# A change to a kernel

A Trainium2 kernel in Tile. Each change is traced through the code before it is run; then its result is given, and at the end why.

## The inputs

From the reference program:

~~~python
kernel_name = 'mk_adj_preln_d4_adj_512_9f3484'
~~~

The reference program's inputs, by name, type and shape:

~~~text
x: float32 [3327, 512]
adj: int32 [3327, 3327]
L0_gnn_W: float32 [8, 512, 64]
L0_gnn_a1: float32 [8, 64]
L0_gnn_a2: float32 [8, 64]
L1_gnn_W: float32 [512, 512]
L1_gnn_a_l: float32 [4, 128]
L1_gnn_a_r: float32 [4, 128]
L2_gnn_W: float32 [512, 512]
L2_gnn_a: float32 [1, 8, 128]
L3_gnn_W_self: float32 [512, 512]
L3_gnn_b_self: float32 [512]
L3_gnn_W_nb: float32 [512, 512]
L3_gnn_b_nb: float32 [512]
L3_gnn_W_comb: float32 [1024, 512]
L3_gnn_b_comb: float32 [512]
~~~

## The kernel

This version passes the check below. Parts that the changes do not touch are left out, as marked.

~~~python
from contextlib import ExitStack
import concourse.bass as bass
import concourse.tile as tile
from concourse import mybir
from concourse.masks import make_identity
from concourse._compat import with_exitstack
F32 = mybir.dt.float32
BF16 = mybir.dt.bfloat16
I32 = mybir.dt.int32
U32 = mybir.dt.uint32
FP8 = mybir.dt.float8e4
F32R = mybir.dt.float32r
AF = mybir.ActivationFunctionType
ALU = mybir.AluOpType
AX = mybir.AxisListType
PSUM = bass.MemoryType.PSUM
DRAM = bass.MemoryType.DRAM
P = 128
EPS = 1e-5
SLOPE = 0.2
S_MIN = 1e-35
BIG = 2.0 ** 30
S2_MAX = 30.0
S_CLIP = 40.0
GP_ON_DVE = [(5, 12, 19), tuple(range(18, 26)), (4, 9, 14, 19, 24)]
KIND = "bssvv"
@with_exitstack
def tile_gnn(ctx: ExitStack, tc: tile.TileContext, x, adj, W0, a01, W1, al, ar, W2, a2,
             Ws, bs, Wn, bn, Wc, bc, out):
    nc = tc.nc
    N, D = x.shape
    NT = (N + P - 1) // P
    KC = D // P
    main = ctx.enter_context(ExitStack())
    def pn(t):
        return min(P, N - t * P)
    PER = 4
    chunks = [(t, min(PER, NT - t)) for t in range(0, NT, PER)]
    where = {t0 + k: (c, k) for c, (t0, n) in enumerate(chunks) for k in range(n)}
    JG = [(0, 6), (6, 6), (12, 6), (18, 4), (22, 4)]
    JM = max(n for _, n in JG)
    jwhere = {j0 + i: (g, i) for g, (j0, n) in enumerate(JG) for i in range(n)}
    heads = [8, 4, 8]
    WMAX = PER * P
    const = main.enter_context(tc.tile_pool(name="const", bufs=1))
    dram = main.enter_context(tc.tile_pool(name="scratch", bufs=1, space=DRAM))
    ps = main.enter_context(tc.tile_pool(name="ps", bufs=2, space=PSUM))
    accs = main.enter_context(tc.tile_pool(name="accs", bufs=4, space=PSUM))
    ident = const.tile([P, P], F32, name="ident")
    make_identity(nc, ident)
    identb = const.tile([P, P], BF16, name="identb")
    nc.vector.tensor_copy(identb, ident)
    negI = const.tile([P, P], F32, name="negI")
    nc.vector.tensor_scalar(negI, ident, -1.0, None, op0=ALU.mult)
    ones_row = const.tile([16, P], F32, name="ones_row")
    nc.vector.memset(ones_row, 1.0)
    neghalf = const.tile([P, 1], F32, name="neghalf")
    nc.vector.memset(neghalf, -0.5)
    deg2 = const.tile([P, NT], F32, name="deg2")
    nc.vector.memset(deg2, 2.0)
    rdeg2 = const.tile([P, NT], F32, name="rdeg2")
    bias = const.tile([P, D], F32, name="bias")
    dg1 = const.tile([P, NT, P], FP8, name="dg1")
    flagf = const.tile([1, 1], F32, name="flagf")
    nc.vector.memset(flagf, 0.0)
    A_BUFS = [7, 6, 8]
    xs = [x] + [[dram.tile([n * P, D], F32, name=f"x{l}_{c}") for c, (_, n) in enumerate(chunks)]
                for l in range(1, 4)]
    maskd = [[dram.tile([P, nt, nj, P], FP8, name=f"mask_{c}_{g}") for g, (_, nj) in enumerate(JG)]
             for c, (_, nt) in enumerate(chunks)]
    s1d = [[dram.tile([H, nt, P], F32, name=f"s1_{l}_{c}") for c, (_, nt) in enumerate(chunks)]
           for l, H in enumerate(heads)]
    def dims(l):
        H = heads[l]
        DA = D // H + 1
        AO = -(-(3 * DA + 1) // 8) * 8 if l != 1 else 3 * DA + 1
        return H, DA, AO, 2 * AO
    abd = []
    for l in range(3):
        H, DA, AO, HW = dims(l)
        if l == 1:
            abd.append([dram.tile([H, 2, P, nj, AO], BF16, name=f"ab{l}_{g}") if KIND[g] == "b" else
                        dram.tile([H, 2, P, nj, 2 * DA], F32, name=f"ab{l}_{g}") for g, (_, nj) in enumerate(JG)])
        else:
            abd.append([dram.tile([H, P, nj, HW], BF16, name=f"ab{l}_{g}") for g, (_, nj) in enumerate(JG)])
    y1d = [dram.tile([n * P, D], F32, name=f"y1_{c}") for c, (_, n) in enumerate(chunks)]
    y2d = [dram.tile([P, nj, 2, D], F32, name=f"y2_{g}") for g, (_, nj) in enumerate(JG)]
    Xd = [dram.tile([D, D], F32, name=f"X{i}") for i in range(2)]
    def x_rows(l, t):
        if l == 0:
            return x[t * P:t * P + pn(t), :]
        c, k = where[t]
        return xs[l][c][k * P:k * P + pn(t), :]
    mk = main.enter_context(tc.tile_pool(name="mk", bufs=6))
    work = main.enter_context(ExitStack())
    pre = work.enter_context(tc.tile_pool(name="pre", bufs=2))
    def transposed(src, pool, name, bufs=2, behind=None):
        tp = ps.tile([P, KC, P], F32, name="tp", bufs=2)
        for k in range(KC):
            tr = nc.tensor.transpose(tp[:, k, :], src[:, k * P:(k + 1) * P], ident)
            if k == 0 and behind:
                after(tr, behind)
        dst = pool.tile([P, KC, P], F32, name=name, bufs=bufs)
        copied.append(nc.scalar.copy(dst, tp).ins.name)
        return dst
    def after(inst, name):
        tc.add_manual_dep(inst.ins, name, mybir.DependencyInfo(mybir.DependencyClass.NoSync,
                                                               mybir.DependencyReason.SCHED_ONLY))
    def move(eng, to, src, n):
        m = n - n % 16
        ld = eng.dma_start(to[:m], src[:m])
        return [ld] if m == n else [ld, eng.dma_start(to[m:n], src[m:n])]
# ... lines 113 to 117 left out
    WW = D // 2 + 8
    def load_comb(i):
        wc = pre.tile([P, KC, 2 * WW], F32, name="w")
        wc = wc[:, :, :D]
        ld = nc.sync.dma_start(wc, Wc[i * D:(i + 1) * D, :].rearrange("(c p) o -> p c o", p=P))
        after(ld, stored["gate"])
        return wc
    class Fusion:
        def __init__(self, i, wc):
            self.i, self.wc, self.w = i, wc, {}
            self.w_src, self.b_src = ((Ws, bs), (Wn, bn))[i]
        def load(self, k, behind):
            self.w[k] = pre.tile([P, D], F32, name="xt")
            after(nc.gpsimd.dma_start(self.w[k], self.w_src[k * P:(k + 1) * P, :]), behind)
        def block(self, k, behind):
            w = self.w.pop(k)
            wT = transposed(w, pre, "hT", 2, behind)
            pw = ps.tile([P, D], F32, name="mm")
            for m in range(KC):
                nc.tensor.matmul(pw, wT[:, m, :], self.wc[:, m, :], start=(m == 0), stop=(m == KC - 1))
            nc.scalar.copy(w, pw)
            nc.gpsimd.dma_start(Xd[self.i][k * P:(k + 1) * P, :], w)
        def load_biases(self):
            if self.i == 0:
                after(nc.gpsimd.dma_start(bias, bc.partition_broadcast(P)), stored["gate"])
            self.b = pre.tile([P, KC], F32, name="bv", bufs=1)
            with nc.allow_non_contiguous_dma(reason="512 values"):
                after(nc.gpsimd.dma_start(self.b, self.b_src.rearrange("(c p) -> p c", p=P)), stored["gate"])
        def biases(self, behind):
            pb = ps.tile([P, D], F32, name="mm")
            for m in range(KC):
                mm = nc.tensor.matmul(pb, self.b[:, m:m + 1].to_broadcast([P, P]), self.wc[:, m, :],
                                      start=(m == 0), stop=(m == KC - 1))
                if m == 0:
                    after(mm, behind)
            nc.vector.tensor_add(bias, bias, pb)
    def mask_steps(pool, t, g):
# ... lines 155 to 159 left out
        def load():
            at = q["at"] = pool.tile([P, JM * P], BF16, name="at", bufs=4)
            if n < P:
                nc.vector.memset(at, 0.0)
            elif w < nj * P:
                nc.vector.memset(at[:, w:nj * P], 0.0)
            ld = nc.gpsimd.dma_start(at[:n, :w], adj[t * P:t * P + n, j0 * P:j0 * P + w])
            after(ld, gone[-1] if gone else stored[NT - 1] if c else relus[-3])
        def turn():
            at = q["at"]
            if c == 0:
                tp = q["tp"] = ps.tile([P, 8, P], BF16, name="tp", bufs=2)
                for j in range(nj):
                    nc.tensor.transpose(tp[:, j, :], at[:, j * P:(j + 1) * P], identb)
                compare()
            else:
                tp = q["tp"] = mp.tile([P, JM, P], BF16, name="tr", bufs=5)
                tr = nc.sync.dma_start(tp[:, :nj], at[:, :nj * P], transpose=True)
                after(tr, gone[-1] if gone else stored[NT - 1])
        def compare():
            tp = q["tp"]
            st = masks0[g][:, k] if c == 0 else pool.tile([P, JM, P], FP8, name="st", bufs=4)[:, :nj]
# ... lines 182 to 184 left out
            if j0 <= t < j0 + nj:
                d = pool.tile([P, P], BF16, name="d", bufs=1)
# ... lines 187 to 193 left out
        def store():
            nc.sync.dma_start(maskd[c][g][:, k], q["st"])
            hooks.done += 1
        return (load, turn) if c == 0 else (load, lambda: None, turn, lambda: None, compare, store)
    def mask_view(c, g):
        nt, nj = chunks[c][1], JG[g][1]
        m = mk.tile([P, PER * JM * P], FP8, name="m")
        return m[:, :nt * nj * P].rearrange("p (k j i) -> p k j i", k=nt, j=nj)
# ... lines 202 to 215 left out
    def set_loops(loops, behind=None):
        for to, d in loops:
            cp = nc.gpsimd.tensor_copy(to, d)
            if behind:
                after(cp, behind)
    class Layer:
        pass
    DH = D // 8
    a_srcs = [a01, (al, ar), (a2[0, :, :DH], a2[0, :, DH:])]
    def open_layer(l):
        L = Layer()
        L.l = l
        L.to_store = []
        if l == 3:
            L.w = []
            for i in range(2):
                w = pre.tile([P, KC, 2 * WW], F32, name="w")[:, :, :D]
# ... lines 233 to 235 left out
        H = heads[l]
        DK = D // H
        H2 = H // 2
        w = pre.tile([P, KC, 2 * WW], F32, name="w")[:, :, :2 * (D // 2 + H)]
        L.w = w.rearrange("p c (f o) -> p c f o", f=2)
        av = []
        for i in range(2):
            av.append(pre.tile([P, 2, H2, DK], F32, name="h"))
# ... lines 244 to 247 left out
        for k in range(KC):
            for f in range(2):
# ... lines 250 to 253 left out
                else:
                    W = (W1, W2)[l - 1]
# ... lines 256 to 258 left out
        def fold(i, k):
            pr = pre.tile([P, 2, H2, DK], F32, name="e" if l or i else "AB", bufs=1)
            m = (nc.gpsimd if l == 0 and i else nc.vector).tensor_mul(
                pr, L.w[:, k, :, :D // 2].rearrange("p f (g o) -> p f g o", g=H2), av[i])
            if gone or i:
                after(m, gone[-1] if gone else relus[1])
            nc.vector.tensor_reduce(L.w[:, k, :, D // 2 + i * H2:D // 2 + (i + 1) * H2], pr, AX.X, ALU.add)
        hooks.small = [lambda i=i, k=k: fold(i, k) for k in range(KC) for i in range(2)]
        L.ks2 = pre.tile([P, NT, H], F32, name="ks2")
        L.ns2 = pre.tile([P, NT, H], F32, name="ns2")
        L.s12 = pre.tile([P, 2, NT, H], F32, name="s12", bufs=1)
        nc.vector.memset(L.s12, 0.0)
        return L
    def norm(xt, pool, behind=None):
        st = pre.tile([P, 6], F32, name="st", bufs=4)
        bn = nc.vector.bn_stats(st, xt)
        if behind:
            after(bn, behind)
        mv = pre.tile([P, 4], F32, name="mv", bufs=4)
        stats.append(nc.vector.bn_aggr(mv[:, 0:2], st).ins.name)
        nc.gpsimd.tensor_scalar(mv[:, 2:3], mv[:, 1:2], EPS, None, op0=ALU.add)
        nc.gpsimd.tensor_tensor(mv[:, 2:3], mv[:, 2:3], neghalf, ALU.pow)
        nc.gpsimd.tensor_scalar(mv[:, 3:4], mv[:, 0:1], mv[:, 2:3], -1.0, op0=ALU.mult, op1=ALU.mult)
        return mv
    def normed(xt, mv, pool, behind=None):
        h = pool.tile([P, D], F32, name="h", bufs=2)
        act = nc.scalar.activation(h, xt, AF.Relu, bias=mv[:, 3:4], scale=mv[:, 2:3])
        if behind:
            after(act, behind)
        relus.append(act.ins.name)
        return h
    def high(v):
        b = v.bitcast(BF16)
        names = "abcd"[:len(v.shape) - 1]
        return b.rearrange(f"p {' '.join(names[:-1])} ({names[-1]} two) -> p {' '.join(names)} two", two=2)[..., 1]
    def pieces(L, t, AB, pool, first, behind=None):
        l = L.l
        g, jj = jwhere[t]
        H, DA, AO, HW = dims(l)
        o, two = (t % 2, 2) if first else (0, 1)
        if o == 0:
            L.pt = pool.tile([P, H, 2, two, AO] if l == 1 else [P, H, two, HW], BF16, name="pt", bufs=3 if first else 2)
        pt = L.pt
        def dst(s, a):
            if l == 1:
                return pt[:, :, a, o, s * DA:(s + 1) * DA]
            return pt[:, :, o, a * AO + s * DA:a * AO + (s + 1) * DA]
        r = pool.tile([P, 2, H, DA], F32, name="r", bufs=2 if first else 1)
# ... lines 307 to 331 left out
    def products(L, pws, hT, o, e):
        for f, pw in enumerate(pws):
            for k in range(KC):
                mm = nc.tensor.matmul(pw[:, o:e], hT[:, k, :], L.w[:, k, f, o:e], start=(k == 0), stop=(k == KC - 1))
                if o and k == 0:
                    after(mm, L.mm)
                L.mm = mm.ins.name
    def projected(L, t, hT, first, pws=None):
        l, n = L.l, pn(t)
        H, DA, AO, HW = dims(l)
        H2 = H // 2
        full = D // 2 + H
        if pws:
            products(L, pws, hT, D // 2, full)
        else:
            pws = [(accs if first else ps).tile([P, full], F32, name="acc" if first else "mm") for f in range(2)]
            products(L, pws, hT, 0, D // 2 if first and t < 2 else full)
            if first and t < 2:
                return pws
        for f, pw in enumerate(pws):
            nc.vector.tensor_scalar(L.s12[:n, :, t, f * H2:(f + 1) * H2],
                                    pw[:n, D // 2:].rearrange("p (i h) -> p i h", i=2), -S_CLIP, S_CLIP,
                                    op0=ALU.max, op1=ALU.min)
        return pws
    def scaled(L, t, pws, pool, first, behind=None):
        H, DA, AO, HW = dims(L.l)
        DK, H2 = DA - 1, H // 2
        s2 = L.s12[:, 1, t, :]
        AB = pool.tile([P, 2, H, DA], F32, name="AB", bufs=2 if first else 1)
        ex = nc.scalar.activation(AB[:, 0, :, DK], s2, AF.Exp)
        if behind:
            after(ex, behind)
        ex = nc.scalar.activation(AB[:, 1, :, DK], s2, AF.Exp, scale=SLOPE)
        if behind:
            after(ex, behind)
        for f in range(2):
            hs = slice(f * H2, (f + 1) * H2)
            nc.vector.tensor_mul(AB[:, :, hs, :DK],
                                 pws[f][:, None, :D // 2].rearrange("p a (h d) -> p a h d", h=H2).to_broadcast([P, 2, H2, DK]),
                                 AB[:, :, hs, DK:DA].to_broadcast([P, 2, H2, DK]))
        return AB
    def parts(L, t, AB, pool, first, behind=None):
        l = L.l
        g, jj = jwhere[t]
        H, DA, AO, HW = dims(l)
        H2 = H // 2
        if l == 1 and KIND[g] != "b":
            for f in range(2):
                hs = slice(f * H2, (f + 1) * H2)
                pt = pool.tile([P, H2, 2, 2, DA], F32R, name="pt", bufs=2)
                v = pt.rearrange("p h a s d -> p s a h d")
                cp = nc.scalar.copy(v[:, 0], AB[:, :, hs])
                if behind:
                    after(cp, behind)
                nc.vector.tensor_sub(v[:, 1], AB[:, :, hs], v[:, 0].bitcast(F32))
                L.to_store.append((abd[l][g][hs, :, :, jj, :].rearrange("h a p w -> p h a w"),
                                   pt.rearrange("p h a s d -> p h a (s d)").bitcast(F32)))
        else:
            pieces(L, t, AB, pool, first, behind)
        if t == JG[g][0] + JG[g][1] - 1:
            js = slice(JG[g][0], t + 1)
            nc.vector.tensor_scalar(L.ks2[:, js], L.s12[:, 1, js, :], BIG, None, op0=ALU.mult)
            nc.vector.tensor_scalar(L.ns2[:, js], L.s12[:, 1, js, :], -1.0, None, op0=ALU.mult)
    def project_last(L, t, hT, i, behind=None):
        n = pn(t)
        c, kk = where[t]
        g, jj = jwhere[t]
        pw = ps.tile([P, D], F32, name="mm")
        for k in range(KC):
            mm = nc.tensor.matmul(pw, hT[:, k, :], L.w[i][:, k, :], start=(k == 0), stop=(k == KC - 1))
            if k == 0 and behind:
                after(mm, behind)
        L.mm = mm.ins.name
        if i == 0:
            def add():
                y = pre.tile([P, D], F32, name="AB", bufs=1)
                sm = nc.vector.tensor_add(y, pw, bias)
                if behind:
                    after(sm, stats[-chunks[-1][1]])
                move(nc.sync, y1d[c][kk * P:kk * P + n, :], y, n)
            if behind:
                return add
            add()
        else:
            pt = pre.tile([P, 2, D], F32R, name="pt")
            nc.scalar.copy(pt[:, 0], pw)
            nc.vector.tensor_sub(pt[:, 1], pw, pt[:, 0].bitcast(F32))
            nc.sync.dma_start(y2d[g][:, jj], pt.bitcast(F32))
    def send_s1(L, t, pool, first):
        c, k = where[t]
        t0, nt = chunks[c]
        if k + 1 < nt:
            return
        H = heads[L.l]
        tps = ps.tile([PER * H, P], F32, name="mm" if first else "tp", bufs=2)
        nc.tensor.transpose(tps[:nt * H], L.s12[:, 0, t0:t0 + nt, :].rearrange("p t h -> p (t h)"), ident)
        s1t = pool.tile([PER * 8, P], F32, name="s1t", bufs=2)
        nc.scalar.copy(s1t[:nt * H], tps[:nt * H])
        (nc.sync if first else nc.gpsimd).dma_start(s1d[L.l][c].rearrange("h t p -> t h p"), s1t[:nt * H])
    def node_stages(L, t, get_x, pool, first=False):
        q = {}
        late = L.l == 3 and t >= NT - 4
        def behind():
            return gone[-1] if gone else None
        def statistics():
            q["mv"] = norm(q["x"], pool, relus[-2] if first and t > 1 else behind())
        def relu():
            q["h"] = normed(q["x"], q["mv"], pool, copied[-1] if t == NT - 1 and not first else behind())
        def turn():
            b = L.mm if t == NT - 1 and not first else behind()
            q["hT"] = transposed(q["h"], mp, "A", A_BUFS[2], b) if late else transposed(q["h"], pool, "hT", 2, b)
        def own():
            if late:
                left.append(lambda: project_last(L, t, q["hT"], 0, gone[-1]))
            else:
                project_last(L, t, q["hT"], 0)
        def send():
            for to, pt in L.to_store:
                nc.sync.dma_start(to, pt)
            L.to_store = []
            send_s1(L, t, pool, first)
        if first:
            stages = [lambda: (q.update(x=get_x()), statistics(), relu(), get_x(7 if t else 2)), turn,
                      lambda: parts(L, t, scaled(L, t, projected(L, t, q["hT"], first, q.get("pws")), pool, first), pool,
                                    first), send]
            if t > 1:
                stages.insert(2, lambda: None)
            if t == 0:
                stages.insert(2, lambda: q.update(pws=projected(L, t, q["hT"], first)))
            elif t == 1:
                stages[1] = lambda: (turn(), q.update(pws=projected(L, t, q["hT"], first)))
            return stages
        stages = [lambda: q.update(x=get_x()), statistics, relu, turn]
        if L.l == 3:
            return stages + [lambda: project_last(L, t, q["hT"], 1), own]
        return stages + [lambda: q.update(pw=projected(L, t, q["hT"], first)),
                         lambda: q.update(AB=scaled(L, t, q["pw"], pool, first, behind())),
                         lambda: parts(L, t, q["AB"], pool, first, behind()), send]
    def close_terms(L):
        l = L.l
        H = heads[l]
        s2v = L.s12[:, 1].rearrange("p t h -> p h t")
        ex = pre.tile([P, 2 * H], F32, name="ex", bufs=1)
        nc.vector.tensor_reduce(ex[:, :H], s2v, AX.X, ALU.max)
        nc.vector.tensor_reduce(ex[:, H:], s2v, AX.X, ALU.min)
        nc.vector.tensor_scalar(ex[:, H:], ex[:, H:], -1.0, None, op0=ALU.mult)
        tp = ps.tile([2 * H, P], F32, name="tp", bufs=2)
        nc.tensor.transpose(tp, ex, ident)
        m = pre.tile([16, 1], F32, name="mx", bufs=1)
        nc.vector.tensor_reduce(m[:2 * H], tp, AX.X, ALU.max)
        dgm = pre.tile([16, 16], F32, name="dgm", bufs=1)
        nc.vector.tensor_scalar(dgm[:2 * H, :2 * H], ident[:2 * H, :2 * H], m[:2 * H], None, op0=ALU.mult)
        pM = ps.tile([P, 2 * H], F32, name="mm")
        nc.tensor.matmul(pM, ones_row[:2 * H, :], dgm[:2 * H, :2 * H], start=True, stop=True)
        M = pre.tile([P, 2 * H], F32, name="M", bufs=1)
        nc.vector.tensor_copy(M, pM)
        fl = pre.tile([1, 1], F32, name="fl", bufs=1)
        nc.vector.tensor_reduce(fl, M[0:1, :], AX.X, ALU.max)
        nc.vector.tensor_scalar(fl, fl, S2_MAX, None, op0=ALU.is_gt)
        nc.vector.tensor_max(flagf, flagf, fl)
        L.c = pre.tile([P, NT, 2, H], F32, name="cpm")
        Mb = M[:, None, :H].to_broadcast([P, NT, H])
        s1v = L.s12[:, 0]
        uv = pre.tile([P, D], F32, name="e", bufs=1)
        u, v = [uv[:, o:o + NT * H].rearrange("p (t h) -> p t h", h=H) for o in (0, D // 2)]
        nc.vector.tensor_scalar(u, Mb, SLOPE, None, op0=ALU.mult)
        nc.vector.tensor_scalar(v, s1v, 1.0 - SLOPE, None, op0=ALU.mult)
        nc.vector.tensor_sub(L.c[:, :, 0, :], v, u)
        nc.vector.scalar_tensor_tensor(L.c[:, :, 0, :], Mb, -1.0, L.c[:, :, 0, :], op0=ALU.mult, op1=ALU.min)
        nc.vector.tensor_add(v, v, Mb)
        nc.vector.tensor_max(v, v, u)
        nc.vector.tensor_scalar(L.c[:, :, 1, :], v, -1.0, None, op0=ALU.mult)
        nc.scalar.activation(L.c, L.c, AF.Exp)
    class Hooks:
        def __init__(self):
            self.masks, self.tiles, self.flying, self.small, self.done = [], [], [], [], 0
        def run(self, every, n, masks=1, steps=1):
            for st in list(self.flying):
                for _ in range(min(steps, len(st))):
                    st.pop(0)()
                if not st:
                    self.flying.remove(st)
            if self.small:
                self.small.pop(0)()
            if self.tiles and n % every == 0:
                st = self.tiles.pop(0)
                st.pop(0)()
                self.flying.append(st)
            for _ in range(masks):
                if self.masks:
                    self.masks.pop(0)()
        def drain(self):
            while self.tiles or self.flying:
                self.run(1, 0, 0)
    def real(a, g, ks, th):
        nj = JG[g][1]
        k0, k1 = ks[0], ks[-1] + 1
        t = mp.tile([P, 2, nj, P], F32R, name="ts" if KIND[g] == "s" else "tv", bufs=3 if KIND[g] == "s" else 2)
        (nc.scalar.copy if KIND[g] == "s" else nc.vector.tensor_copy)(t[:, :k1 - k0, :nj], th[a][g][:, k0:k1])
        return t
    ahead = {}
    early = {}
    def pieces_tile(L, pool, g):
        nj = JG[g][1]
        HW = dims(L.l)[3]
        if L.l == 0 and nj == 4 and gone:
            tl = mp.tile([P, nj * HW], BF16, name="abx", bufs=4)
        else:
            tl = pool.tile([P, JM * HW], BF16, name="ab", bufs=6 if L.l == 0 else 7)
        return tl[:, :nj * HW].rearrange("p (j w) -> p j w", j=nj)
    def matrices(L, nt, h, g, s1v, mask, pt, gt):
        l = L.l
        j0, nj = JG[g]
        gv, pv = [t[:, :nt * nj * P].rearrange("p (k j i) -> p k j i", k=nt, j=nj) for t in (gt, pt)]
        gu, pu = [t[:, :nt * nj * P].bitcast(U32) for t in (gt, pt)]
        mu = mask.rearrange("p k j i -> p (k j i)").bitcast(U32)
        def compare(jj):
            j = j0 + jj
            if j in GP_ON_DVE[l]:
                nc.vector.tensor_scalar(gv[:, :, jj, :], s1v, L.ns2[:, j, h:h + 1], 2.0,
                                        op0=ALU.is_gt, op1=ALU.mult, saturate=False)
            else:
                nc.scalar.activation(gv[:, :, jj, :], s1v, AF.Relu, bias=L.ks2[:, j, h:h + 1], scale=BIG,
                                     saturate=False)
        def split():
            nc.vector.tensor_tensor(pu, gu, mu, ALU.bitwise_and)
            if l != 1:
                nc.vector.tensor_tensor(gu, pu, mu, ALU.bitwise_xor)
        return pv, gv, (pu, mu), [lambda jj=jj: compare(jj) for jj in range(nj)] + [split]
    def score_rows(l, t0, nt, h):
        s1b = rp.tile([P, WMAX], F32, name="s1b", bufs=2)
        v = s1b[:, :nt * P].rearrange("p (k i) -> p k i", k=nt)
        nc.sync.dma_start(v, s1d[l][where[t0][0]][h].partition_broadcast(P))
        return v
    def attention(L, hooks, open_next, close):
        l = L.l
        H, DA, AO, HW = dims(l)
        DK = DA - 1
        masks = mask_tiles(0, l == 1) if l else masks0
        for c, (t0, nt) in enumerate(chunks):
            last = c + 1 == len(chunks)
            A = [mp.tile([P, D], F32, name="A", bufs=A_BUFS[l]) for _ in range(nt)]
            hook = 0
            for h in range(H):
                if last and h == H - 1:
                    for k in range(nt):
                        x_last[t0 + k] = load_x(l, t0 + k, mp, "A", A_BUFS[l], behind=gone[-1])
                    fusion = close()
                    if fusion:
                        fusion.load_biases()
# ... lines 582 to 585 left out
                for a in range(2 if l == 1 else 1):
                    row = []
                    for g, (_, nj) in enumerate(JG):
                        if l == 1:
                            tl = mp.tile([P, JM * 2 * DA], F32R, name="ab", bufs=7)
# ... lines 591 to 602 left out
                if c == 0 and h == (1 if l == 1 else 3):
                    stored["gate"] = ld.ins.name
                    N_ = open_next()
                th, flip = [[], []], []
                for g in range(len(JG)):
                    if g in early:
                        pv, gv = early.pop(g)
                    else:
                        pt = mp.tile([P, PER * JM * P], FP8, name="tht", bufs=10 if l == 1 else 7)
                        gt = pt if l == 1 else mp.tile([P, PER * JM * P], FP8, name="gt", bufs=7)
# ... lines 613 to 619 left out
                R = mp.tile([P, PER, 2, DA], F32, name="R", bufs=1)
                deg = l == 0 and h == 0
                for a in range(2 if l == 1 else 1):
# ... lines 623 to 627 left out
                    for ks, js in passes:
                        thr = {}
                        for j in js:
# ... lines 631 to 636 left out
                            for k in ks:
                                if j == 0:
                                    acc[k] = accs.tile([P, 512], F32, name="acc")
# ... lines 640 to 673 left out
                    if a == 0:
                        for pu, mu in flip:
                            nc.vector.tensor_tensor(pu, pu, mu, ALU.bitwise_xor)
                        if h == H - 1 and not last:
                            pending = loops
                if h == H - 1 and not last:
                    set_loops(pending, gone[-2])
                if c == 0 and h == 0:
                    close_terms(L)
                Rv = R[:, :nt]
                nc.vector.tensor_mul(Rv, Rv, L.c[:, t0:t0 + nt, :, h:h + 1].to_broadcast([P, nt, 2, DA]))
                num = R[:, :, 0, :]
                nc.vector.tensor_add(num[:, :nt], Rv[:, :, 0, :], Rv[:, :, 1, :])
                rc = mp.tile([P, PER, 1], F32, name="rc")
                nc.vector.tensor_scalar(rc[:, :nt], num[:, :nt, DK:DA], S_MIN, None, op0=ALU.max)
                nc.vector.reciprocal(rc[:, :nt], rc[:, :nt])
                for k in range(nt):
                    nc.vector.tensor_scalar(A[k][:, h * DK:(h + 1) * DK], num[:, k, :DK], rc[:, k], None, op0=ALU.mult)
                if deg:
                    dv = slice(t0, t0 + nt)
                    nc.vector.tensor_scalar(rdeg2[:, dv], deg2[:, dv], 2.0, None, op0=ALU.max)
                    nc.vector.reciprocal(rdeg2[:, dv], rdeg2[:, dv])
                if h == H - 2 and not last:
                    while l == 0 and hooks.done < (t0 + nt + chunks[c + 1][1]) * len(JG):
                        hooks.masks.pop(0)()
                    nmasks, loops = mask_tiles(c + 1, "later") if l == 1 else (mask_tiles(c + 1), [])
            masks = nmasks
            hooks.tiles += [node_stages(N_, t0 + k, lambda t=t0 + k, a=A[k]: finish(l, t, a), pre) for k in range(nt)]
        hooks.run(1, 0, 0)
        fusion = close()
        if fusion:
            for k in range(2):
                fusion.block(k, gone[-1])
            fusion.biases(gone[-1])
        adds = run_left()
        hooks.drain()
        for add in adds:
            add()
        if fusion:
            for k in range(2, KC):
                fusion.load(k, gone[-1])
                fusion.block(k, gone[-1])
        for add in run_left():
            add()
    y2 = []
    def load_y2(pool, g, name=None):
        tl = pool.tile([P, JG[g][1], 2, D], F32R, name=f"y2_{g}", bufs=1)
        ld = nc.gpsimd.dma_start(tl.bitcast(F32), y2d[g])
        if name:
            tc.add_manual_dep(ld.ins, name, mybir.DependencyInfo(mybir.DependencyClass.Sync,
                                                                 mybir.DependencyReason.DATA))
        y2.append(tl)
    x_last = {}
    def load_x(l, t, pool, *name, behind=None):
        n = pn(t)
        xt = pool.tile([P, D], F32, name=name[0], bufs=name[1])
        if n < P:
            st = (nc.gpsimd if behind else nc.vector).memset(xt, 0.0)
            if behind:
                after(st, behind)
        for ld in move(nc.gpsimd if behind else nc.sync, xt, x_rows(l, t), n):
            if behind or l == 0:
                after(ld, behind or gone[0])
        return xt
    def finish(l, t, a):
        n = pn(t)
        xt = x_last.pop(t) if t in x_last else load_x(l, t, pre, "xt", 2)
        e = pre.tile([P, D], F32, name="e", bufs=1)
        after(nc.scalar.activation(e, a, AF.Relu, scale=-1.0), gone[-1])
        nc.scalar.activation(e, e, AF.Exp, scale=-1.0)
        nc.vector.scalar_tensor_tensor(e, e, -1.0, a, op0=ALU.add, op1=ALU.max)
        nc.gpsimd.tensor_add(xt, xt, e)
        nc.gpsimd.dma_start(x_rows(l + 1, t), xt[:n])
        return xt
    hooks = Hooks()
    def lay_out(pool, *tags):
        for name, n, dt, bufs in tags:
            pool.tile([P, n], dt, name=name, bufs=bufs)
    left = []
    def run_left():
        adds = [project() for project in left]
        left.clear()
        return adds
    def in_steps(work):
        n = len(work[0])
        return [lambda ss=[work[i - s][s] for s in range(n)[::-1] if 0 <= i - s < len(work)]: [s() for s in ss]
                for i in range(len(work) + n - 1)]
    rp = work.enter_context(tc.tile_pool(name="rows", bufs=1))
    lay_out(rp, ("s1b", WMAX, F32, 2))
    masking = ExitStack()
    bp = masking.enter_context(tc.tile_pool(name="pieces", bufs=1))
    lay_out(bp, ("ab", JM * 400, BF16, 6))
    ip = masking.enter_context(tc.tile_pool(name="masks", bufs=1))
    with tc.tile_pool(name="first", bufs=1) as fp:
        lay_out(fp, ("pt", 16 * 400, BF16, 3), ("AB", 1040, F32, 2), ("r", 1040, F32, 2), ("hT", D, F32, 2))
        xa = []
        def first_x(t, lead=6):
            while len(xa) < min(NT, t + lead):
                u = len(xa)
                xt = fp.tile([P, D], F32, name="xt", bufs=7)
                if pn(u) < P:
                    nc.vector.memset(xt, 0.0)
                for ld in move(nc.scalar if u > 1 else nc.sync, xt, x_rows(0, u), pn(u)):
                    if relus:
                        after(ld, relus[-1])
                xa.append(xt)
            return xa[t]
        first_x(0, 2)
        L = open_layer(0)
        masks0 = [mask_view(0, g) for g in range(len(JG))]
        order = [(t, g) for g in range(len(JG)) for t in range(PER)]
        order += [(t, g) for t in range(PER, NT) for g in range(len(JG))]
        hooks.masks = in_steps([mask_steps(ip, t, g) for t, g in order[:20]])
        hooks.tiles = [node_stages(L, t, lambda lead=1, t=t: first_x(t, lead), fp, True) for t in range(NT)]
        folds, hooks.small = hooks.small, []
        for n in range(2):
            hooks.run(1, 0, 0)
        for f in folds:
            f()
        while hooks.tiles or hooks.flying:
            n += 1
            hooks.run(1, 0, 1 if n >= 4 else 0)
            if n == 7:
                early["s1"] = score_rows(0, 0, PER, 0)
            for g in range(3):
                if n == (8, 15, 21)[g]:
                    if g == 0:
                        b = pre.tile([P, KC, 2 * WW], F32, name="w").rearrange("p c o -> p (c o)")
                    else:
                        b = pre.tile([P, 8, 1, 400], BF16, name="pt", bufs=2).rearrange("p h o w -> p (h o w)")
                    b = b.bitcast(FP8)
                    s = PER * JM * P
                    pv, gv, _, steps = matrices(L, PER, 0, g, early["s1"], masks0[g], b[:, :s], b[:, s:2 * s])
                    hooks.small += steps
                    early[g] = pv, gv
        while hooks.small:
            hooks.small.pop(0)()
    A, R = [("A", D, F32, n) for n in A_BUFS], ("R", PER * 2 * 129, F32, 1)
    ab, gt, tht = ("ab", JM * 400, BF16, 7), ("gt", PER * JM * P, FP8, 7), ("tht", PER * JM * P, FP8, 7)
    tags = [[A[0], ("R", PER * 2 * 65, F32, 1), tht, ("tr", JM * P, BF16, 5), ("abx", 4 * 400, BF16, 4), gt],
            [A[1], ("ab", JM * 258, F32R, 7), R, ("ts", 2 * JM * P, F32R, 3), ("tv", 2 * 4 * P, F32R, 2), tht[:3] + (10,)],
            [A[2], ab, ("R", PER * 2 * 65, F32, 1), tht, gt]]
    hooks.masks = in_steps([mask_steps(ip, t, g) for t, g in order[20:]])
    for l in range(3):
        att = ExitStack()
        if l == 2:
            yp = main.enter_context(tc.tile_pool(name="early", bufs=1, side="right", reuse_waits="tile"))
        mp = att.enter_context(tc.tile_pool(name=f"att{l}", bufs=1, reuse_waits="tile"))
        lay_out(mp, *tags[l])
        nxt = []
        def open_next():
            nxt.extend([open_layer(l + 1), Fusion(l, load_comb(l)) if l < 2 else None])
            return nxt[0]
        def close():
            return nxt[1]
        attention(L, hooks, open_next, close)
        att.close()
        if l == 0:
            masking.close()
        L = nxt[0]
    dm = const.tile([P, 1], F32, name="dm")
    nc.vector.tensor_reduce(dm, deg2, AX.X, ALU.min)
    dt = ps.tile([1, P], F32, name="tp", bufs=2)
    nc.tensor.transpose(dt, dm, ident)
    dr = const.tile([1, 1], F32, name="dr")
    nc.vector.tensor_reduce(dr, dt, AX.X, ALU.min)
    nc.vector.tensor_scalar(dr, dr, 1.0, None, op0=ALU.is_lt)
    nc.vector.tensor_max(flagf, flagf, dr)
    work.close()
    with tc.tile_pool(name="agg", bufs=1, reuse_waits="tile") as op:
        y2n = [(f"y2_{g}", nj * 2 * D, F32R, 1) for g, (_, nj) in enumerate(JG)]
        lay_out(op, ("y1", D, F32, 3), ("xo", D, F32, 3), ("o", D, F32, 3), y2n[4], ("gap", 40 * 1024, FP8, 1),
                y2n[3], ("mf", JM * P, F32R, 6), y2n[1], y2n[2])
        rows = {}
        def own_rows(t):
            n = pn(t)
            c, k = where[t]
            y1 = op.tile([P, D], F32, name="y1", bufs=3)
            move(nc.sync, y1, y1d[c][k * P:k * P + n, :], n)
            xt = op.tile([P, D], F32, name="xo", bufs=3)
            move(nc.sync, xt, x_rows(3, t), n)
            rows[t] = y1, xt
        m0 = mask_tiles(0)
        for g in range(1, len(JG)):
            load_y2(op, g)
        for t in range(3):
            own_rows(t)
        for c, (t0, nt) in enumerate(chunks):
            masks = m0 if c == 0 else mask_tiles(c)
            kss = [range(nt)] if c == 0 else [[k] for k in range(nt)]
            for ks in kss:
                acc = {k: accs.tile([P, 512], F32, name="acc") for k in ks}
                for g, (j0, nj) in enumerate(JG):
                    for k in ks:
                        mf = op.tile([P, JM, P], F32R, name="mf", bufs=6)
                        if g % 2:
                            nc.vector.tensor_copy(mf[:, :nj], masks[g][:, k])
                        else:
                            nc.scalar.copy(mf[:, :nj], masks[g][:, k])
                        for jj in range(nj):
                            for s in range(2):
                                nc.tensor.matmul(acc[k], mf[:, jj, :], y2[g][:, jj, s, :],
                                                 start=(j0 + jj == 0 and s == 0), stop=(j0 + jj == NT - 1 and s == 1))
                for k in ks:
                    t = t0 + k
                    n = pn(t)
                    if t not in rows:
                        own_rows(t)
                    y1, xt = rows[t]
                    o = op.tile([P, D], F32, name="o", bufs=3)
                    nc.vector.scalar_tensor_tensor(o[:n], acc[k][:n], rdeg2[:n, t:t + 1], y1[:n], op0=ALU.mult, op1=ALU.add)
                    nc.vector.scalar_tensor_tensor(o[:n], o[:n], 0.0, xt[:n], op0=ALU.max, op1=ALU.add)
                    move(nc.sync, out[t * P:t * P + n, :], o, n)
    flag = const.tile([1, 1], I32, name="flag")
    nc.vector.tensor_copy(flag, flagf)
    wide = nc.values_load(flag, min_val=0, max_val=1, skip_runtime_bounds_check_because="a comparison gives 0 or 1")
    main.close()
    with tc.If(wide > 0):
        general_path(tc, x, adj, W0, a01, W1, al, ar, W2, a2, Ws, bs, Wn, bn, Wc, bc, out)
DOWN, UP = 2.0 ** -64, 2.0 ** 64
@with_exitstack
def general_path(ctx: ExitStack, tc: tile.TileContext, x, adj, W0, a01, W1, al, ar, W2, a2,
                 Ws, bs, Wn, bn, Wc, bc, out):
    nc = tc.nc
    N, D = x.shape
    NT = (N + P - 1) // P
    KC = D // P
    HD = 8
    DH = D // HD
    DA = DH + 1
    def pn(t):
        return min(P, N - t * P)
    per = 6
    chunks, t0 = [], 0
    n_ch = (NT + per - 1) // per
    for c in range(n_ch):
        n = (NT - t0 + (n_ch - c) - 1) // (n_ch - c)
        chunks.append((t0, n))
        t0 += n
    wid = [min(N, (t0 + n) * P) - t0 * P for t0, n in chunks]
    WMAX = max(n for _, n in chunks) * P
    where = {t0 + k: (c, k) for c, (t0, n) in enumerate(chunks) for k in range(n)}
    def splits(w):
        return [(s, min(512, w - s)) for s in range(0, w, 512)]
    const = ctx.enter_context(tc.tile_pool(name="gp_const", bufs=1))
    dram = ctx.enter_context(tc.tile_pool(name="gp_scratch", bufs=1, space=DRAM))
    ps = ctx.enter_context(tc.tile_pool(name="gp_ps", bufs=2, space=PSUM))
    accs = ctx.enter_context(tc.tile_pool(name="gp_accs", bufs=2, space=PSUM))
    maskT = [const.tile([P, NT, n * P], FP8, name=f"maskT{c}") for c, (_, n) in enumerate(chunks)]
    ident = const.tile([P, P], F32, name="ident")
    make_identity(nc, ident)
    identb = const.tile([P, P], BF16, name="identb")
    nc.vector.tensor_copy(identb, ident)
    ones_b = const.tile([P, 1], BF16, name="ones_b")
    nc.vector.memset(ones_b, 1.0)
    neghalf = const.tile([P, 1], F32, name="neghalf")
    nc.vector.memset(neghalf, -0.5)
    rdeg = const.tile([P, NT], F32, name="rdeg")
    iso = const.tile([P, NT], F32, name="iso")
    xs = [x] + [[dram.tile([n * P, D], F32, name=f"gx{l}_{c}") for c, (_, n) in enumerate(chunks)]
                for l in range(1, 4)]
    def x_rows(l, t):
        if l == 0:
            return x[t * P:t * P + pn(t), :]
        c, k = where[t]
        return xs[l][c][k * P:k * P + pn(t), :]
    def layernorm_relu(pool, l, t):
        n = pn(t)
        xt = pool.tile([P, D], F32, name="xt", bufs=3)
        nc.sync.dma_start(xt[:n], x_rows(l, t))
        st = pool.tile([P, 6], F32, name="st")
        nc.vector.bn_stats(st[:n], xt[:n])
        mv = pool.tile([P, 4], F32, name="mv")
# ... lines 947 to 951 left out
        h = pool.tile([P, D], F32, name="h")
        nc.scalar.activation(h[:n], xt[:n], AF.Relu, bias=mv[:n, 3:4], scale=mv[:n, 2:3])
        return h
    def transposed(pool, src, n, name):
        tp = ps.tile([P, KC, P], F32, name="tp")
        for k in range(KC):
            nc.tensor.transpose(tp[:, k, :n], src[:n, k * P:(k + 1) * P], ident[:n, :n])
        dst = pool.tile([P, KC, P], F32, name=name)
        nc.vector.tensor_copy(dst[:, :, :n], tp[:, :, :n])
        return dst
    att = ExitStack()
    ap_ = att.enter_context(tc.tile_pool(name="gp_att", bufs=1))
    wh = ap_.tile([P, NT, HD, DA], F32, name="wh")
    nc.gpsimd.memset(wh[:, :, :, DH:DA], 1.0)
    s2a = ap_.tile([P, NT, HD], F32, name="s2a")
    nc.vector.memset(s2a, 0.0)
    s2b = ap_.tile([P, NT, HD], F32, name="s2b")
    wmean = ap_.tile([P, D], F32, name="wmean")
    inv_n = ap_.tile([P, P], F32, name="inv_n")
    nc.vector.memset(inv_n, 1.0 / N)
    dg = [ap_.tile([P, NT, P], FP8, name=f"dg{i}") for i in range(2)]
    negI = ap_.tile([P, P], F32, name="negI")
    nc.vector.tensor_scalar(negI, ident, -1.0, None, op0=ALU.mult)
    QT = 7
    def load_mask(pool, t):
# ... lines 977 to 979 left out
        for j0 in range(0, NT, QT):
            nj = min(QT, NT - j0)
            w = min(nj * P, N - j0 * P)
            at = pool.tile([P, QT * P], BF16, name="at", bufs=3)
# ... lines 984 to 988 left out
            tp = ps.tile([P, 8, P], BF16, name="tp")
# ... lines 990 to 995 left out
    def degree(t):
        n = pn(t)
        c, k = where[t]
        dp = ps.tile([P, 1], F32, name="mm")
        for j in range(NT):
            m = pn(j)
            nc.tensor.matmul(dp[:n], maskT[c][:m, j, k * P:k * P + n], ones_b[:m],
                             start=(j == 0), stop=(j == NT - 1))
        nc.vector.tensor_scalar(iso[:n, t:t + 1], dp[:n], 0.5, None, op0=ALU.is_lt)
        nc.vector.tensor_scalar(rdeg[:n, t:t + 1], dp[:n], 1.0, None, op0=ALU.max)
        nc.vector.reciprocal(rdeg[:n, t:t + 1], rdeg[:n, t:t + 1])
    def set_diagonal(which):
        for t in range(NT):
            c, k = where[t]
            nc.gpsimd.tensor_copy(maskT[c][:, t, k * P:(k + 1) * P], dg[which][:, t, :])
    def exact_maximum(H, pool, u):
        for c, (t0, nt) in enumerate(chunks):
            w_ = wid[c]
            cm = pool.tile([P, per, HD], F32, name="cm")
            for h in range(H):
                run = pool.tile([P, WMAX], F32, name="run", bufs=1)
                nc.vector.memset(run, -0.5)
                for j in range(NT):
                    m = pn(j)
                    z = pool.tile([P, WMAX], F32, name="z", bufs=1)
# ... lines 1021 to 1023 left out
                for k in range(nt):
                    n = pn(t0 + k)
                    tp = ps.tile([P, P], F32, name="tp")
                    nc.tensor.transpose(tp[:n], run[:, k * P:k * P + n], ident)
                    nc.vector.tensor_reduce(cm[:n, k, h:h + 1], tp[:n], AX.X, ALU.max)
            for k in range(nt):
                n = pn(t0 + k)
                tp = ps.tile([HD, P], F32, name="tp")
# ... lines 1032 to 1034 left out
    def row_terms(l, H, pool, s1, rows):
        u = pool.tile([HD, N], F32, name="u", bufs=1)
        exact_maximum(H, pool, u)
        for s in range(0, N, 512):
# ... lines 1039 to 1041 left out
            cb = pool.tile([HD, 512], F32, name="cb")
            nc.vector.scalar_tensor_tensor(cb[:H, :n], uc, SLOPE, uc, op0=ALU.mult, op1=ALU.max)
            r = pool.tile([HD, 2, 512], F32, name="r")
# ... lines 1045 to 1048 left out
    def attention(l, H, w_src, a_src):
        DK = D // H
        sub = HD // H
        rows = dram.tile([H, 2, N], F32, name=f"growterms{l}")
        with tc.tile_pool(name=f"gp_pre{l}", bufs=2) as pre:
            w = pre.tile([P, KC, D], F32, name="w", bufs=1)
# ... lines 1055 to 1057 left out
            wa = pre.tile([P, 2, KC, HD], F32, name="wa", bufs=1)
            with tc.tile_pool(name=f"gp_score{l}", bufs=2) as sp:
                for i in range(2):
                    ab = sp.tile([P, H, DK], F32, name="ab")
                    nc.scalar.dma_start(ab, a_src[i].partition_broadcast(P))
                    for k in range(KC):
                        pr = sp.tile([P, H, DK], F32, name="pr")
                        nc.vector.tensor_mul(pr, w[:, k, :].rearrange("p (g o) -> p g o", g=H), ab)
                        nc.vector.tensor_reduce(wa[:, i, k, :H], pr, AX.X, ALU.add)
            s1 = pre.tile([HD, N], F32, name="s1", bufs=1)
            def project(lp, t, hT):
                n = pn(t)
                pw = ps.tile([P, D], F32, name="mm")
# ... lines 1071 to 1073 left out
                p2 = ps.tile([P, HD], F32, name="mm")
# ... lines 1075 to 1078 left out
                p1 = ps.tile([HD, P], F32, name="mm")
# ... lines 1080 to 1082 left out
            with tc.tile_pool(name=f"gp_ln{l}", bufs=2) as lp:
# ... lines 1084 to 1096 left out
            if l != 1:
                pm = ps.tile([P, D], F32, name="mm")
# ... lines 1099 to 1102 left out
            with tc.tile_pool(name=f"gp_rows{l}", bufs=2) as rp:
                row_terms(l, H, rp, s1, rows)
        with tc.tile_pool(name=f"gp_main{l}", bufs=2) as mp:
            def normalise(c, g, acc, A):
                _, nt = chunks[c]
                w_ = wid[c]
                ev = mp.tile([DA, WMAX], F32, name="ev")
                nc.scalar.copy(ev[:, :w_], acc[:DA, :w_])
                tp = ps.tile([P, nt, DA], F32, name="tp")
# ... lines 1112 to 1114 left out
                rc = mp.tile([P, per, 1], F32, name="rc")
# ... lines 1116 to 1120 left out
            def finish(c, A):
                t0, nt = chunks[c]
                for k in range(nt):
                    t = t0 + k
                    n = pn(t)
                    xt = mp.tile([P, D], F32, name="xt")
# ... lines 1127 to 1130 left out
                    e = mp.tile([P, D], F32, name="e")
# ... lines 1132 to 1136 left out
            def groups(c):
                nt = chunks[c][1]
                last = wid[c] - (nt - 1) * P
                return [(0, nt, P)] if last == P else [(0, nt - 1, P), (nt - 1, nt, last)]
            todo = []
            for c, (t0, nt) in enumerate(chunks):
                w_ = wid[c]
                A = mp.tile([P, per, D], F32, name="A", bufs=1)
                for h in range(H):
                    rb = mp.tile([P, 2, WMAX], F32, name="rb")
                    nc.sync.dma_start(rb[:, :, :w_], rows[h, :, t0 * P:t0 * P + w_].partition_broadcast(P))
                    acc = [accs.tile([P, WMAX], F32, name="acc") for _ in range(sub)]
                    for j in range(NT):
                        m = pn(j)
                        y = mp.tile([P, WMAX], F32, name="y", bufs=3)
# ... lines 1152 to 1155 left out
                        p = mp.tile([P, WMAX], F32, name="p", bufs=3)
# ... lines 1157 to 1169 left out
    def head_blocks(w):
        return lambda k: w[:, k * P:(k + 1) * P, :].rearrange("h p o -> p h o")
    def plain_blocks(w):
        return lambda k: w[k * P:(k + 1) * P, None, :]
    attention(0, 8, head_blocks(W0), a01)
    set_diagonal(1)
# ... lines 1176 to 1179 left out
    gp = ctx.enter_context(tc.tile_pool(name="gp_agg", bufs=1))
    wx = [gp.tile([P, KC, D], F32, name=f"wx{i}") for i in range(2)]
    bias = gp.tile([P, D], F32, name="bias")
    with tc.tile_pool(name="gp_fuse", bufs=1) as fp:
        wc = fp.tile([P, 2 * KC, D], F32, name="wc")
        nc.scalar.dma_start(wc, Wc.rearrange("(c p) o -> p c o", p=P))
        b = fp.tile([P, 2, KC], F32, name="b")
        nc.scalar.dma_start(bias, bc.partition_broadcast(P))
        for i, (w_src, b_src) in enumerate(((Ws, bs), (Wn, bn))):
            with nc.allow_non_contiguous_dma(reason="512 values"):
                nc.scalar.dma_start(b[:, i, :], b_src.rearrange("(c p) -> p c", p=P))
            w = fp.tile([P, KC, D], F32, name="w", bufs=2)
            nc.scalar.dma_start(w, w_src.rearrange("(c p) o -> p c o", p=P))
            for k in range(KC):
                wT = transposed(fp, w[:, k, :], P, "wT")
                pw = ps.tile([P, D], F32, name="mm")
# ... lines 1196 to 1198 left out
        pb = ps.tile([P, D], F32, name="mm")
# ... lines 1200 to 1203 left out
    hp = ctx.enter_context(tc.tile_pool(name="gp_hs", bufs=1))
    hs = hp.tile([P, NT, 3, D], BF16, name="hs")
    with tc.tile_pool(name="gp_ln3", bufs=2) as lp:
# ... lines 1207 to 1213 left out
    with tc.tile_pool(name="gp_out", bufs=2) as op:
        def aggregate(t):
            n = pn(t)
            c, k = where[t]
            pa = accs.tile([P, D], F32, name="acc")
            for j in range(NT):
                m = pn(j)
                for s in range(3):
                    nc.tensor.matmul(pa[:n], maskT[c][:m, j, k * P:k * P + n], hs[:m, j, s, :],
                                     start=(j == 0 and s == 0), stop=(j == NT - 1 and s == 2))
            ag = op.tile([P, D], F32, name="ag")
            nc.scalar.activation(ag[:n], pa[:n], AF.Copy, scale=rdeg[:n, t:t + 1])
            return t, ag
        def dense(t, ag):
            n = pn(t)
            tp = ps.tile([P, KC, P], F32, name="tp")
# ... lines 1230 to 1233 left out
            hT = op.tile([P, KC, P], F32, name="hT")
            nc.vector.tensor_copy(hT[:, :, :n], tp[:, :, :n])
            aT = transposed(op, ag, n, "aT")
            po = ps.tile([P, D], F32, name="mm")
# ... lines 1238 to 1241 left out
            xt = op.tile([P, D], F32, name="xt")
            nc.sync.dma_start(xt[:n], x_rows(3, t))
            o = op.tile([P, D], F32, name="o")
# ... lines 1245 to 1254 left out
_INS = ["x", "adj", "L0_gnn_W", "L0_gnn_a1", "L0_gnn_a2", "L1_gnn_W", "L1_gnn_a_l", "L1_gnn_a_r", "L2_gnn_W",
        "L2_gnn_a", "L3_gnn_W_self", "L3_gnn_b_self", "L3_gnn_W_nb", "L3_gnn_b_nb", "L3_gnn_W_comb", "L3_gnn_b_comb"]
_OUT = ((3327, 512), "float32")
def kernel(**inputs):
# ... lines 1259 to 1265 left out
    for name in _INS:
        a = _np.ascontiguousarray(inputs[name])
        arrays[f"in_{name}_dram"] = a
        args.append(nc.dram_tensor(f"in_{name}_dram", a.shape, _mybir.dt.from_np(a.dtype), kind="ExternalInput").ap())
    out = nc.dram_tensor("out_0_dram", _OUT[0], _mybir.dt.from_np(_np.dtype(_OUT[1])), kind="ExternalOutput").ap()
# ... lines 1271 to 1276 left out
~~~

## The check

Each version is built for the chip and then run in the instruction-level simulator with its race detector on. The run must end, and the outputs must be finite and agree with the reference within bounds. A version can fail by a data race, a semaphore race, a deadlock, NaN or inf, wrong values, a read of memory that it has not written, or a refusal by the build. The simulator fills memory that was never written with NaN and refuses most reads of bytes that still belong to an earlier tile. Tile gives a tile its slot at its first write; tiles of one tag take their slots in the order in which the code first writes them, while other ready work may be reordered; a deadlock over slots is found when the kernel is built. The race detector takes semaphore waits and drains, with what follows from them, as order. Queue order serves between TensorE's matmuls and transposes, except in the row-tile case below; on another engine it does not order a compute instruction's write after an earlier compute instruction's read, whatever the distance. It also counts as data races, when nothing orders them, two engines on one PSUM bank and 32-partition quadrant, reads included; two matmuls from different row tiles of one tiling mode into one bank and quadrant; and two Pool instructions in which different Q7 cores both read or both write the same 16 partitions, the cores being counted from each operand's start partition. A wait on an engine's compute instruction covers its earlier compute instructions. Most reads of SBUF or PSUM bytes last written under another tensor's name are refused, padding included.

## Change 1, to the kernel above

~~~diff
--- before.py
+++ after.py
@@ -456,6 +456,7 @@
                                     first), send]
             if t > 1:
                 stages.insert(2, lambda: None)
+                stages[0:1] = [lambda: (q.update(x=get_x()), statistics()), lambda: (relu(), get_x(7))]
             if t == 0:
                 stages.insert(2, lambda: q.update(pws=projected(L, t, q["hT"], first)))
             elif t == 1:
@@ -793,10 +794,10 @@
         while hooks.tiles or hooks.flying:
             n += 1
             hooks.run(1, 0, 1 if n >= 4 else 0)
-            if n == 7:
+            if n == 8:
                 early["s1"] = score_rows(0, 0, PER, 0)
             for g in range(3):
-                if n == (8, 15, 21)[g]:
+                if n == (9, 16, 22)[g]:
                     if g == 0:
                         b = pre.tile([P, KC, 2 * WW], F32, name="w").rearrange("p c o -> p (c o)")
                     else:
~~~

### Trace

1. The diff, hunk by hunk.
- Hunk 1, `node_stages` with `first` and `t > 1`: stage 0 splits into [load + statistics] and [relu + prefetch]. Five stages become six. Tags touched: fp "xt" (bufs 7), pre "st"/"mv" (bufs 4), fp "h" (bufs 2), and the lists `relus`, `stats`, `xa`.
- Hunk 2a: `score_rows(0, 0, PER, 0)` moves from n == 7 to n == 8. It touches "s1b" and `s1d[0][0]`.
- Hunk 2b: the early `matrices` calls move from n = 8, 15, 21 to 9, 16, 22. They touch `L.ks2`/`L.ns2`, `masks0[g]`, and pre "w"/"pt".

2. Timetable. The `for n in range(2)` loop does runs n=0 and n=1; the while loop starts at n=2. Each run advances `flying`, pops one `small`, then starts tile t=n.
- t=0 (five stages): relu 0, turn 1, proj 2, parts 3, send 4.
- t=1 (four stages): relu 1, turn 2, parts 3, send 4.
- t≥2 before: stage 0 at t, turn t+1, parts t+3, send t+4.
- t≥2 after: `insert(2, None)` gives [s0, turn, None, parts, send], then s0 splits. Stats at t, relu t+1, turn t+2, parts t+4, send t+5.
- `steps=1` throughout, and tile 25 sends at n=30, where the loop ends.

3. Index `relus[-2]` in `statistics`.
- t=2 at n=2: relus = [r0, r1], so it names r0.
- t=3 at n=3: r2 was traced earlier in that run, so it names r1.
- t=25 names r23, since r24 is traced earlier in run 25.
- The index is always valid and always points to an earlier-traced instruction, so no cycle arises from it.

4. Is x loaded before `statistics` reads it? `get_x()` has lead=1, so `first_x` fills `len(xa)` only up to t+1.
- n=0: `get_x(2)` leaves xa at 2.
- n=1: `get_x(7)` for t=1 fills up to 8.
- n=2: t=2 only reads xa[2].
- n=3: the relu stage of t=2 fills to 9. In general, xa holds t+6 tiles at run t.
- The `while len(xa) < min(NT, t + lead)` condition with lead=1 gives t+1 tiles, so `xa[t]` exists in every case.

5. Can "xt" with 7 slots deadlock?
- Tile u=7 is traced at n=1 and needs u0's slot. u0's readers, stats0 and r0, are already traced.
- Tile u=t+6 is traced right after relu t and needs the slot of tile t-1, whose relu was traced one run earlier.
- The edge `after(ld, relus[-1])` names relu t, the same instruction as before the change.
- Every load waits only on earlier-traced work.

6. Lifetimes of the other tags.
- "mv" lives from n=t to t+1, so two are live of 4.
- "h": turn t-1 and relu t share run t+1. `flying` is oldest first, so turn t-1 is traced before relu t. Two slots suffice.
- "hT": written at t+2 and read at t+4. In run t+4, parts t is traced before turn t+2 writes the third hT, so two slots suffice.
- "acc" (4 slots): t0 and t1 hold all four until their parts at n=3. t2 now allocates at n=6, later than before.
- No pool grows.

7. Does `score_rows` read `s1d[0][0]` after its write? Chunk 0 is tiles 0–3, and `send_s1` fires at t=3, now at n=8. The `if n == 8` test follows `hooks.run`, so the store `dma_start(s1d[L.l][c]...)` is traced first. Tile's dependency on that DRAM tile gives the load its wait.

8. Are `ks2`/`ns2` written before the early compares? They are written in `parts` at `t == JG[g][0] + JG[g][1] - 1`, that is t = 5, 11, 17, now at n = 9, 15, 21.
- g=0: `matrices` is called after run 9. It only allocates `b` and appends lambdas. compare(0) runs at n=10, after parts 5 at n=9.
- g=0 has seven steps, n=10 to 16. g=1 is appended after run 16 and runs n=17 to 23, with 17 > 15.
- g=2 is appended after run 22 and queues behind g=1's last step. It runs n=24 to 30, with 24 > 21. All steps finish within the loop.
- `early["s1"]` is set at n=8, before its use at n=9.

9. Masks. Twenty items with two steps each give 21 steps, popped from n=4 to n=24. Group g's four tiles finish turning at n = 4+4g+4, which is 8, 12, 16. The splits at n = 16, 23, 30 come later.
- Mask loads use `relus[-3]`. At n=4, relus = [r0..r3], since relu 3 runs at n=4, so it names r1.
- Parts of `mask_steps`, `pieces` and `open_layer` are left out, and nothing is assumed about them.

10. PSUM "tp" (2 slots) is shared by `transposed` and the mask turns. Each tile is written and read within one stage, so the shifted interleave cannot hold a slot across runs. The `b` tiles take free pre "w"/"pt" slots as before. `pieces` pairing through `L.pt` keeps tile order: t0 and t1 at n=3, then one tile per run from n=6.

11. Weighing. No printed line gives a fault. The riskiest access is compare(0) of g=0 reading `L.ks2[:, 0:6]`. It is closed by `parts` of t=5 writing it in run 9, one run before the popped step. Next is the `s1d` load, closed by `hooks.run` preceding `if n == 8`. The remaining risk is a slot deadlock from scheduler reordering. The forecast is a pass.

Verdict before the run: it passes the check (chance of passing: 87 in 100).

### Result

The version passed the check.

## Why change 1 passed

A near version produced NaN or inf:

~~~text
NonfiniteError: s1_0_0_142 has 65536 nan elements, 100%
~~~

From that version to this one:

~~~diff
--- before.py
+++ after.py
@@ -795,8 +795,8 @@
             n += 1
             hooks.run(1, 0, 1 if n >= 4 else 0)
-            if n == 7:
+            if n == 8:
                 early["s1"] = score_rows(0, 0, PER, 0)
             for g in range(3):
-                if n == (8, 15, 21)[g]:
+                if n == (9, 16, 22)[g]:
                     if g == 0:
                         b = pre.tile([P, KC, 2 * WW], F32, name="w").rearrange("p c o -> p (c o)")
~~~

Splitting stage 0 delays every tile with `t > 1` by one run: `send` moves from run t+4 to t+5. `send_s1` returns early on `if k + 1 < nt`, so `s1d[0][0]` is stored only by tile 3, now in run 8. The read in `score_rows`, `nc.sync.dma_start(v, s1d[l][where[t0][0]][h].partition_broadcast(P))`, is the weak place.

The rule comes from the code's trace order: Tile makes a read wait only on writes traced before it. `if n == 8:` follows `hooks.run`, so the store is traced first and the load waits on it.

The near version kept `if n == 7:`, so its load came one run before the store and read unwritten scratch, which the simulator fills with NaN. The message names `s1_0_0_142`, matching `f"s1_{l}_{c}"` at l=0, c=0. Its 65536 elements match 128 partitions × 4 × 128. In the original kernel `n == 7` was safe because tile 3 sent in run 7. On a chip the early load would likely fetch stale bytes (not run).

The shift to `(9, 16, 22)` has slack. `ks2`/`ns2` are written in runs 9, 15 and 21. With `(8, 15, 21)` the first compare would pop in run 9, after `flying` has run `parts` of tile 5.

The trace in hindsight. Step 7 decided it: tile 3 sends in run 8, and `if n == 8` follows `hooks.run`. Step 11 ranked the `L.ks2` read above the `s1d` load, but the near version failed at `s1d`.

Step 4, "xa holds t+6 tiles at run t": `min(NT, ...)` caps it at 26, reached in run 20, and run 1 holds 8.

Step 5, "traced one run earlier": for t=2, relu 1 is in run 1 and relu 2 in run 3, two runs apart.

Step 10 rested on left-out lines of `compare` and `pieces`, and on "as before" for the `b` slots. The pass settles the slot-deadlock doubt of step 11, since the build completed.

Step 11, compare(0) "reading `L.ks2[:, 0:6]`": that is the range `parts` writes; compare(0) reads only `L.ks2[:, j, h:h + 1]` at j=0, h=0.

To carry over. When a stage is added to a software pipeline traced by a run counter, recompute the run in which each producer is traced. Check every read keyed to a fixed count such as `n == 8` against it, including the order inside that run.
